# A change to a kernel

A Trainium2 kernel in raw Bass. Each change is traced through the code before it is run; then its result is given, and at the end why.

## The inputs

From the reference program:

~~~python
kernel_name = 'mk_xattn_ffn_d4_seqx_r8_94c0ba'
~~~

The reference program's inputs, by name, type and shape:

~~~text
x: float32 [32, 64, 128]
ctx_1024: float32 [32, 64, 128]
L0_xattn_ln1_g: float32 [128]
L0_xattn_ln1_b: float32 [128]
L0_xattn_ln2_g: float32 [128]
L0_xattn_ln2_b: float32 [128]
L0_xattn_Wq: float32 [128, 1024]
L0_xattn_Wkv: float32 [128, 2048]
L0_xattn_Wo: float32 [1024, 128]
L0_ffn_ln_gamma: float32 [128]
L0_ffn_ln_beta: float32 [128]
L0_ffn_fc1_q: int32 [128, 512]
L0_ffn_fc1_scales: float32 [1, 512]
L0_ffn_fc1_bias: float32 [512]
L0_ffn_fc2_q: int32 [512, 128]
L0_ffn_fc2_scales: float32 [4, 128]
L0_ffn_fc2_bias: float32 [128]
L1_xattn_Wq: float32 [128, 128]
L1_xattn_bq: float32 [128]
L1_xattn_Wk: float32 [128, 128]
L1_xattn_bk: float32 [128]
L1_xattn_Wv: float32 [128, 128]
L1_xattn_bv: float32 [128]
L1_xattn_Wo: float32 [128, 128]
L1_xattn_bo: float32 [128]
L1_ffn_w_r1: float32 [128, 32]
L1_ffn_b_r1: float32 [32]
L1_ffn_w_r2: float32 [32, 8]
L1_ffn_b_r2: float32 [8]
L1_ffn_w_h1: float32 [128, 32]
L1_ffn_b_h1: float32 [32]
L1_ffn_w_h2: float32 [32, 1]
L1_ffn_b_h2: float32 [1]
L1_ffn_expert_w1: float32 [8, 256, 64]
L1_ffn_expert_b1: float32 [8, 64]
L1_ffn_expert_w2: float32 [8, 64, 384]
L1_ffn_expert_b2: float32 [8, 384]
L1_ffn_w_s1: float32 [256, 64]
L1_ffn_b_s1: float32 [64]
L1_ffn_w_s2: float32 [64, 384]
L1_ffn_b_s2: float32 [384]
L1_ffn_shared_weight: float32 []
L1_ffn_w_f1: float32 [128, 256]
L1_ffn_b_f1: float32 [256]
L1_ffn_w_f2: float32 [256, 128]
L1_ffn_b_f2: float32 [128]
L1_ffn_integration_weight: float32 [128]
L1_ffn_mu: float32 [128]
L2_xattn_Wq: float32 [128, 128]
L2_xattn_bq: float32 [128]
L2_xattn_Wk: float32 [128, 128]
L2_xattn_bk: float32 [128]
L2_xattn_Wv: float32 [128, 128]
L2_xattn_bv: float32 [128]
L2_xattn_Wo: float32 [128, 128]
L2_xattn_bo: float32 [128]
L2_ffn_W_in: float32 [128, 512]
L2_ffn_b_in: float32 [512]
L2_ffn_W_out: float32 [512, 128]
L2_ffn_b_out: float32 [128]
L3_xattn_Wq: float32 [128, 128]
L3_xattn_bq: float32 [128]
L3_xattn_Wk: float32 [128, 128]
L3_xattn_bk: float32 [128]
L3_xattn_Wv: float32 [128, 128]
L3_xattn_bv: float32 [128]
L3_xattn_Wo: float32 [128, 128]
L3_xattn_bo: float32 [128]
L3_ffn_gate_w: float32 [8, 128]
L3_ffn_weight: float32 [8, 128, 128]
~~~

## The kernel

This version passes the check below. Parts that the changes do not touch are left out, as marked.

~~~python
from contextlib import ExitStack
import numpy as np
import concourse.bass as bass
from concourse import mybir
F32 = mybir.dt.float32
BF16 = mybir.dt.bfloat16
I32 = mybir.dt.int32
U32 = mybir.dt.uint32
ALU = mybir.AluOpType
ACT = mybir.ActivationFunctionType
AX = mybir.AxisListType
B, S, D = 32, 64, 128
P = 128
TILES = B * S // P
BANKS = 8
# ... lines 16 to 23 left out
E, HE = 8, 64
EC = E * HE // P
C1 = 512
MAGIC = 12582912.0
class At:
    def __init__(self, n, pair=None):
        self.n, self.pair = n, pair
    def __sub__(self, k):
        return At(self.n - k, self.pair)
    def times(self, a, b=0):
        v = a * self.n + b
        return v if self.pair is None else self.pair * (2 * a) + v
    def valid(self, tiles):
        return 0 <= self.n < tiles
class Banks:
    def __init__(self):
        self.count = [0] * BANKS
    def plan(self, order, tiles, last):
        fills = Fills({job: b if isinstance(b, tuple) else (b, b) for job, b, _ in order})
        for step in range(tiles + last):
            for job, _, lag in order:
                if 0 <= step - lag < tiles:
                    k = fills.banks[job][(step - lag) % 2]
                    fills.at[job, step - lag] = self.count[k]
                    self.count[k] += 1
        fills.per_pair = [sum((b[0] == k) + (b[1] == k) for b in fills.banks.values()) for k in range(BANKS)]
# ... lines 50 to 57 stand in the diff
        return fills
class Fills:
    def __init__(self, banks):
        self.at, self.banks, self.per_pair = {}, banks, None
    def bank(self, job, t):
        b = self.banks[job]
        return b[t.n] if isinstance(b, dict) else b[t.n % 2]
    def before(self, job, t, more=0):
        v = self.at[job, t.n] + more
        return v if t.pair is None else t.pair * self.per_pair[self.bank(job, t)] + v
def run_steps(engine, tiles, last, body):
    for n in range(tiles + last):
        body(At(n))
# ... lines 71 to 97 left out
def build(nc, A, out, stop=99):
    banks = Banks()
    ctx = ExitStack()
    with ctx:
# ... lines 102 to 123 left out
        def col(table, at, name, i=0, n=1):
# ... lines 125 to 159 left out
        ve = sb("ve", [P, 2, NORMS])
# ... lines 161 to 164 left out
        used = {"n": 0}
        def carve(n, start=None, dt=None):
            if start is not None:
                used["n"] = start
            a = arena[:, used["n"]:used["n"] + n]
            used["n"] += n
            assert used["n"] <= ARENA, used
            return a
# ... lines 173 to 179 left out
        full = [sem(f"bank_full{k}") for k in range(BANKS)]
        free = [sem(f"bank_free{k}") for k in range(BANKS)]
        def fill(pe, plan, job, t):
            pe.wait_ge(free[plan.bank(job, t)], plan.before(job, t, 1))
        def filled(eng, plan, job, t):
            eng.wait_ge(full[plan.bank(job, t)], plan.before(job, t, 1))
        def stored(eng, plan, job, t):
            eng.wait_ge(free[plan.bank(job, t)], plan.before(job, t, 2))
        pe_parts, act_parts, dve_parts, pool_parts, sp_parts = [], [], [], [], []
# ... lines 189 to 201 left out
        def sp_load_be2(sp):
            sp.wait_ge(zeroed, 1)
            for q in range(3):
                for n in range(2):
                    sp.dma_start(be2[32 * q + E * n:32 * q + E * (n + 1), n, :], A["b_e2"]).then_inc(loaded_be2, 16)
            sel = A["const"][0:E, slice(CONST["sel"][0], CONST["sel"][0] + EC * P)].rearrange("e (c h k) -> e c h k", c=EC, h=2)
            masks = sel32.rearrange("e (m h k) -> e m h k", m=len(MASKS), h=2)
            for n in range(2):
                for h in range(2):
                    sp.dma_start(masks[E * n:E * (n + 1), n:6:2, h, :], sel[:, 1 - h:EC - h, h, :]).then_inc(loaded_sel, 16)
                sp.dma_start(masks[E * n:E * (n + 1), 6, n, :], sel[:, n * (EC - 1), n, :]).then_inc(loaded_sel, 16)
# ... lines 213 to 215 left out
        def sp_load_w1f(sp):
            def put(name, src, rows=slice(0, P), a=0, width=None):
                s0, s1 = W1S[name][0], W1F[src][0]
                n = width or W1F[src][1]
                sp.dma_start(w1f[rows, s0 + a:s0 + a + n], A["w1f"][0:rows.stop - rows.start, s1:s1 + n]).then_inc(loaded_w1f, 16)
            x0 = W1S["e1x"][0]
            to = w1f[:, x0:x0 + 1024].rearrange("p (w c h k) -> p w c h k", w=2, c=EC, h=2)
            s0 = W1F["e1x"][0]
# ... lines 224 to 260 left out
        f1_derived_ready = sem("f1_derived_ready")
# ... lines 262 to 328 left out
        def dve_setup2(dve):
# ... lines 330 to 341 left out
            nc.vector.tensor_scalar(dv("sw"), dv("tanh"), 0.5, 0.5, ALU.mult, ALU.add).then_inc(f1_derived_ready, 1)
# ... lines 343 to 353 left out
            m.then_inc(f1_derived_ready, 1)
# ... lines 355 to 358 left out
        class Norm:
            def __init__(self, name, i):
                self.i, self.tiles = i, 0
                self.stats_done, self.var_done, self.eps_added, self.rstd_done, self.y_ready = (
                    sem(f"{name}_{x}") for x in ("stats", "var", "eps", "rstd", "y"))
# ... lines 364 to 366 left out
            def stats(self, dve, src, t, base):
                u, n = t.n % 2, t.times(1, base + 1)
                carry(dve, "dve")
                nc.vector.bn_stats(st[:, u, self.i, :], src).then_inc(self.stats_done, 1)
                dve.wait_ge(self.stats_done, n)
                carry(dve, "dve")
                nc.vector.bn_aggr(mv[:, u, self.i, :], st[:, u, self.i, :]).then_inc(self.var_done, 1)
            def root(self, pool, t, base):
                u, n = t.n % 2, t.times(1, base + 1)
                pool.wait_ge(self.var_done, n)
                pool.tensor_tensor(ve[:, u, self.i:self.i + 1], mv[:, u, self.i, 1:2], epsv[:, 0:1], ALU.add) \
                    .then_inc(self.eps_added, 1)
                pool.wait_ge(self.eps_added, n)
                pool.tensor_tensor(rstd[:, u, self.i:self.i + 1], ve[:, u, self.i:self.i + 1], epsv[:, 1:2], ALU.pow) \
                    .then_inc(self.rstd_done, 1)
            def apply(self, dve, src, t, base):
                u, n = t.n % 2, t.times(1, base + 1)
                dve.wait_ge(self.rstd_done, n)
                nc.vector.tensor_scalar(yln[:, u, self.i, :], src, mv[:, u, self.i, 0:1], rstd[:, u, self.i:self.i + 1],
                                        ALU.subtract, ALU.mult).then_inc(self.y_ready, 1)
# ... lines 387 to 395 left out
        def cols(table, t, n=P):
            return table[:, t.n * n:(t.n + 1) * n] if t.pair is None else table[:, bass.ds(t.times(n), n)]
        def xt(t):
            return cols(x_tok, t)
        class Tail:
# ... lines 401 to 410 left out
            def add(self, dve, t, job="out", scale=None, stats=True):
# ... lines 412 to 416 left out
                if scale is None:
                    nc.vector.tensor_tensor(xt(t), xt(t), ps(k, P), ALU.add).then_inc(free[k], 1)
# ... lines 419 to 423 left out
            def stats(self, dve, t, job="out"):
                stored(dve, self.plan, job, t)
                self.norm.stats(dve, xt(t), t, self.base)
            def root(self, pool, t):
                self.norm.root(pool, t, self.base)
            def turned(self, dve, t):
# ... lines 430 to 432 left out
                elif t.pair is not None:
                    dve.wait_ge(full[k], self.plan.before(self.job, t, 1 - self.plan.per_pair[k]))
            def apply(self, dve, t):
                if not self.double:
                    self.turned(dve, t)
                self.norm.apply(dve, xt(t), t, self.base)
            def add_bias(self, pool, t):
                n = len(self.bias)
                if n:
                    pool.wait_ge(self.norm.y_ready, t.times(1, self.base + 1))
                for k, b in enumerate(self.bias):
                    b = yln[:, t.n % 2, self.norm.i, :] if isinstance(b, str) else b
                    if k:
                        pool.wait_ge(self.bias_added, t.times(n, k))
                    carry(pool, "pool")
                    pool.tensor_tensor(xt(t), xt(t), b, ALU.add).then_inc(self.bias_added, 1)
            def stats2(self, dve, t):
                dve.wait_ge(self.norm.y_ready, t.times(1, self.base + 1))
# ... lines 451 to 456 left out
            def turn(self, pe, t):
                norm, base = (normB, self.base2) if self.double else (self.norm, self.base)
                k = self.plan.bank(self.job, t)
                fill(pe, self.plan, self.job, t)
                pe.wait_ge(norm.y_ready, t.times(1, base + 1))
                nc.tensor.transpose(ps(k, P), yln[:, t.n % 2, norm.i, :], ident).then_inc(full[k], 1)
            def store(self, act, t):
                k = self.plan.bank(self.job, t)
                filled(act, self.plan, self.job, t)
                if self.affine:
                    m = nc.scalar.activation(cols(lnT, t), ps(k, P), ACT.Identity, bias=vec(self.affine + "_b"),
                                             scale=vec(self.affine + "_g"))
                else:
                    m = nc.scalar.activation(cols(lnT, t), ps(k, P), ACT.Copy)
                m.then_inc(free[k], 1)
                if self.ready is not None:
                    stored(act, self.plan, self.job, t)
                    act.sem_inc(self.ready, 1)
        def lnT_of(eng, tail, t):
            if tail.ready is not None:
                eng.wait_ge(tail.ready, t.times(1, 1))
# ... lines 478 to 580 left out
        def a0_act(act, step):
# ... lines 582 to 605 left out
            if t.valid(TILES):
                u, k = t.n % 2, a0.bank("lat", t)
                filled(act, a0, "lat", t)
                nc.scalar.activation(kvT[:, u, :, 0:S], ps(k, P).rearrange("p (b k) -> p b k", b=2), ACT.Identity,
                                     bias=vec("ln1_b"), scale=vec("ln1_g"))
                nc.scalar.activation(kvT[:, u, :, S:P], ps(k, P, P).rearrange("p (b k) -> p b k", b=2), ACT.Identity,
                                     bias=vec("ln2_b"), scale=vec("ln2_g")).then_inc(free[k], 1)
# ... lines 613 to 640 left out
        def a0_dve(dve, step):
# ... lines 642 to 644 left out
            if t.valid(TILES):
                for b in range(2):
                    filled(dve, a0, f"s{b}a", t)
                    filled(dve, a0, f"s{b}b", t)
                    nc.vector.tensor_reduce(negmax0[:, b, :], psum[:, 2 * b:2 * b + 2, :].rearrange("p a (g k) -> p (a g) k", g=4),
                                            AX.X, ALU.max, negate=True).then_inc(a0_max, 1)
# ... lines 651 to 818 left out
        a1_ctile, a1_max, a1_exp, a1_rsum, a1_probs = (
            sem(f"a1_{x}") for x in ("ctile", "max", "exp", "rsum", "probs"))
# ... lines 821 to 868 left out
        def a1_act(act, step):
# ... lines 870 to 876 left out
            if t.valid(TILES):
# ... lines 878 to 882 left out
                nc.scalar.activation(qk1[:, u, 1, :], ps(k, P, P), ACT.Identity, bias=vec("a1_bk")).then_inc(free[k], 1)
# ... lines 884 to 891 left out
        def a1_dve(dve, step):
# ... lines 893 to 898 left out
            if t.valid(TILES):
                u, k = t.n % 2, a1.bank("s", t)
                filled(dve, a1, "s", t)
                nc.vector.tensor_reduce(sm1[:, u, 0:1], ps(k, P), AX.X, ALU.max, negate=True).then_inc(a1_max, 1)
# ... lines 903 to 943 left out
        TC = C1 // P
        N1 = B * S // C1
        SRC = ("s", "A", "B")
        ITER = range(2)
        ALPHA, BETA, GATE = range(3)
        SIDE = {"A": slice(0, HE), "B": slice(HE, P)}
        def turns():
            return [((0, 0), None, 1, None), ((1, 0), (0, 0), None, None), ((0, 1), (1, 0), None, None), ((1, 1), (0, 1), 2, None),
                    ((2, 0), (1, 1), 3, 0), ((3, 0), (2, 0), None, 1), ((2, 1), (3, 0), None, None), ((3, 1), (2, 1), None, None)]
        def pe_turn(new, old, routed, ended):
# ... lines 954 to 957 left out
            first = [] if new[0] or new[1] else [("R", 0, 0, None)]
            order = first + (at("O") if new[1] == 0 and new[0] else []) + at("H", 0) + at("H", 1)
# ... lines 960 to 975 left out
        def act_turn(new, old, routed, ended):
            def at(kind, arg=None):
                return [(kind, *new, arg)]
            def of(kind):
                return [(kind, *old, None)] if old else []
            first = [] if new[0] or new[1] else [("R", 0, 0, None)]
            order = first + (at("O") if new[1] == 0 and new[0] else []) + at("H", 0) + at("H", 1) + at("H", 2) + at("H", 3) + at("H", "s")
            order = order[:-2] + [("K", 0, 0, None)] + order[-2:] + [("R", 1, 0, None)] + at("O") + [("K", 1, 0, None)] if first else order
            order += of("F") + ([("R", routed, 0, None)] if routed and not first else []) + at("C", BETA)
            routing = [("K", routed, 0, None)] if routed and not first else []
            if new[1] == 0:
                order += of("ha") + at("D") + at("W") + routing + at("C", GATE)
            else:
                order += at("D") + routing + at("C", GATE) + of("ha") + at("C", ALPHA)
            return order
        def dve_turn(new, old, routed, ended):
            def at(kind, arg=None):
                return [(kind, *new, arg)]
            def of(kind):
                return [(kind, *old, None)] if old else []
            first = [] if new[0] or new[1] else [("L", 0, 0, None), ("K", 0, 0, None)]
            order = first
            for m in MASKS:
                order = order + at("M", m)
            if old and old[1] == 0:
                order += of("V")
            order += [("L", 1, 0, None), ("K", 1, 0, None)] if first else []
            order += at("err") + at("clamp") + ([("L", routed, 0, None)] if routed and not first else [])
            routing = [("K", routed, 0, None)] if routed and not first else []
            if new[1] == 0:
                order += of("G") + ([("Z", ended, 1, None)] if ended is not None else []) + at("S") + routing + at("U") + at("E")
# ... lines 1007 to 1016 stand in the diff
                return [f"h{it}{arg}"]
            if kind == "M":
                return [f"m{it}{arg}"]
            if kind == "B":
                return [f"c{it}A{arg}", f"c{it}B{arg}"]
            if kind == "X":
                return [f"c{it}s{p}" for p in shared_parts(it, arg)]
            return {"R": ["rh"], "L": ["lg"], "O": ["oh"], "W": ["cwA", "cwB"], "Z": ["xo"], "F": [f"hh{it}", f"f1{it}0", f"f1{it}1"],
# ... lines 1025 to 1034 stand in the diff
        f1_Hm = carve(2 * len(MASKS) * C1).rearrange("p (n k t) -> p n k t", n=2, k=len(MASKS))
        f1_bb = carve(2 * 3 * C1).rearrange("p (n s t) -> p n s t", n=2, s=3)
        f1_Hs = w0[:, 0:2 * C1].rearrange("p (n t) -> p n t", n=2)
        f1_cw = w0[:, 2 * C1:8 * C1].rearrange("p (n s t) -> p n s t", n=2, s=3)
        f1_tg = f1_H[:, :, 0:3, :]
        f1_ta = [sclA[:, 0:12, :].rearrange("p h d -> p (h d)").rearrange("p (s t) -> p s t", s=3),
                 prjB[:, 0:12, :].rearrange("p h d -> p (h d)").rearrange("p (s t) -> p s t", s=3)]
        f1_N = [sclA[:, 12:16, :].rearrange("p h d -> p (h d)"),
                prjB[:, 12:16, :].rearrange("p h d -> p (h d)")]
        f1_lg = sb("f1_lg", [P, 2, TC, E])
# ... lines 1045 to 1055 left out
        def s1(name):
# ... lines 1057 to 1062 left out
        def tiles_ready(eng, tail, t):
            eng.wait_ge(free[tail.plan.banks["lnt"][0]], t.times(TC, tail.plan.at["lnt", 0] + TC + 1))
        def w1(name, a=0, b=None, rows_=slice(0, P)):
            s0, n = W1S[name]
            return w1f[rows_, s0 + a:s0 + (n if b is None else b)]
        def f1_pe(pe, x):
            kind, c, it, arg = x
            t, n = At(c), c % 2
            X = lnT[:, c * C1:(c + 1) * C1]
# ... lines 1072 to 1074 left out
            if kind == "R":
                tiles_ready(pe, tail_a1, t)
                k = start("rh")
                nc.tensor.matmul(ps(k), w1("rh"), X, start=True, stop=True).then_inc(full[k], 1)
# ... lines 1079 to 1105 left out
            if kind == "M":
# ... lines 1107 to 1109 left out
                nc.tensor.matmul(ps(k), selb[:, MASKS.index(arg), :], f1_ohT[:, n, :], start=True, stop=True).then_inc(full[k], 1)
# ... lines 1111 to 1119 left out
            if kind == "X":
# ... lines 1121 to 1127 left out
                for s, p in zip("AB", shared_parts(it, arg)):
                    k, r = start(f"c{it}s{p}"), SIDE[s]
                    nc.tensor.matmul(ps(k), w1("s2", p * D, (p + 1) * D, r), f1_Hs[r, n, :], start=True, stop=True).then_inc(full[k], 1)
# ... lines 1131 to 1136 left out
                    nc.tensor.matmul(ps(k), w1("f1", j * P, (j + 1) * P), f1_N[n], start=True, stop=True).then_inc(full[k], 1)
# ... lines 1138 to 1153 left out
        def f1_act(act, x):
            kind, c, it, arg = x
# ... lines 1156 to 1159 left out
            if kind == "R":
                k = take("rh")
                nc.scalar.activation(f1_rb[:, n, :], psum[0:32, k, :], ACT.Gelu, bias=vec("b_r1")[0:32, :]).then_inc(free[k], 1)
# ... lines 1163 to 1165 left out
            if kind == "O":
                k = take("oh")
                nc.scalar.activation(f1_ohT[:, n, :], psum[0:96, k, :].bitcast(BF16)[:, 0:C1], ACT.Copy).then_inc(free[k], 1)
# ... lines 1169 to 1172 left out
            if kind == "H":
                k = take(f"h{it}{arg}")
                o, b = (f1_Hs[:, n, :], col(v1f, VECS, "b_s1")) if arg == "s" else (f1_H[:, n, arg, :], be1[:, arg:arg + 1])
                nc.scalar.activation(o, ps(k), ACT.Gelu, bias=b).then_inc(free[k], 1)
            if kind == "C":
                jobs = [("A", arg), ("B", arg)] + [("s", p) for p in shared_parts(it, arg)]
                for s, p in jobs:
# ... lines 1180 to 1183 left out
                    else:
                        o = f1_tg[:, n, i, :] if p == GATE else f1_ta[n][:, i, :]
                        bias = (dv("hbg") if p == GATE else dv("hba")) if s == "s" else 0.0
                        m = nc.scalar.activation(o, ps(k), ACT.Tanh, bias=bias, scale=0.5)
                    m.then_inc(free[k], 1)
            if kind == "D":
                act.preload_act_table_set("natural_log_exp_and_others")
                act.wait_ge(f1_clamped[n], nth(c, 2, it + 1))
                nc.scalar.activation(f1_lb[:, n, :, :], f1_lb[:, n, :, :], ACT.Exp).then_inc(f1_exped[n], 1)
                act.wait_ge(f1_exped[n], nth(c, 2, it + 1))
                nc.scalar.activation(f1_lb[:, n, :, :], f1_lb[:, n, :, :], ACT.Ln, bias=1.0).then_inc(f1_log[n], 1)
                act.preload_act_table(ACT.Gelu)
            if kind == "F":
                k, r = take(f"hh{it}"), SIDE["B"]
                nc.scalar.activation(f1_bb[r, n, 0, :], psum[r, k, :], ACT.Gelu, bias=col(v1f, VECS, "b_h1")[r, :]).then_inc(free[k], 1)
                for j in range(2):
                    k = take(f"f1{it}{j}")
                    nc.scalar.activation(f1_bb[:, n, 1 + j, :], ps(k), ACT.Gelu, bias=vec("b_f1", j)).then_inc(free[k], 1)
            if kind == "ha":
# ... lines 1203 to 1205 left out
                nc.scalar.activation(f1_lb[:, n, 0, :], ps(k), ACT.Tanh, bias=dv("hbh2"), scale=0.5).then_inc(free[k], 1)
        def f1_dve(dve, x, chain):
            kind, c, it, arg = x
            t, n = At(c), c % 2
            X = lnT[:, c * C1:(c + 1) * C1]
# ... lines 1211 to 1255 left out
            if kind == "M":
# ... lines 1257 to 1259 left out
                nc.vector.tensor_tensor(f1_Hm[:, n, MASKS.index(arg), :], f1_H[:, n, j, :], ps(k), ALU.mult).then_inc(free[k], 1)
# ... lines 1261 to 1280 left out
            if kind == "E":
                o, err = (lb, f1_N[n]) if it else (tg, f1_V[:, n, :])
# ... lines 1283 to 1306 left out
            if kind == "G":
# ... lines 1308 to 1312 left out
                stored(dve, f1, f"f2{it}", t)
                stored(dve, f1, f"ha{it}", t)
                link(nc.vector.scalar_tensor_tensor(out=lb[:, 1, :], in0=lb[:, 0, :], scalar=1.0, in1=lb[:, 1, :], op0=ALU.add, op1=ALU.mult))
                nc.vector.tensor_tensor(X, X, lb[:, 1, :], ALU.add).then_inc(f1_x[n], 1)
            if kind == "Z":
                k = f1.bank("xo", t)
                filled(dve, f1, "xo", t)
                nc.vector.tensor_tensor(cols(x_tok, t, C1), cols(x_tok, t, C1), ps(k), ALU.add).then_inc(free[k], 1)
        def f1_dve_setup(dve):
            dve.wait_ge(f1_derived_ready, 1)
# ... lines 1323 to 1343 stand in the diff
        pe_parts.append(f1_pe_run)
        act_parts.append(f1_act_run)
        dve_parts.append(f1_dve_run)
        def f1_over(eng):
            for c in range(N1 - 2, N1):
                stored(eng, f1, "xo", At(c))
        def sp_load_later(sp):
            f1_over(sp)
            for name, dst, src in LATER:
# ... lines 1353 to 1387 stand in the diff
                        fill(pe, a, f"s{i}", t)
                        for b in range(2):
                            nc.tensor.matmul(psum[b * S:(b + 1) * S, a.bank(f"s{i}", t), 0:QUAD * S], identb[r, r], m23b[r, n - 2, 0:QUAD * S],
                                             start=True, stop=False)
                    stored(pe, a, "qk", t)
                    pe.wait_ge(spread, t.times(1, 1))
                    for i in range(4):
                        r, k = slice(i * 32, (i + 1) * 32), a.bank(f"s{i}", t)
                        for b in range(2):
# ... lines 1397 to 1407 stand in the diff
                        for r in range(2):
                            w = wgt(n, "v").rearrange("p (g q c) -> p g q c", q=2, c=DH2)[:, :, r, :]
# ... lines 1410 to 1423 stand in the diff
                        fill(pe, a, f"t{i}", t)
                        for j in range(4):
# ... lines 1426 to 1439 stand in the diff
                    for i in range(2):
                        stored(pe, a, f"t{i}", t)
                    for g in range(HALF):
                        for b in range(2):
# ... lines 1444 to 1451 stand in the diff
                    fill(pe, a, "qk", t)
# ... lines 1453 to 1467 stand in the diff
                        act.wait_ge(a_built, 2 * (n - 1))
                    if t.n >= 2:
                        filled(act, a, "av", t - 2)
                    for r in range(2):
                        rows_ = slice(r * S, (r + 1) * S)
# ... lines 1473 to 1526 stand in the diff
                    dve.wait_ge(maxed, t.times(1, 1))
                    for i in range(4):
# ... lines 1529 to 1544 stand in the diff
                    dve.wait_ge(inverted, t.times(1, 1))
# ... lines 1546 to 1559 stand in the diff
                        pool.wait_ge(a_half, 2 * (n - 1))
                    if t.n >= 2:
# ... lines 1562 to 1583 stand in the diff
                dve.wait_ge(a_half, 2 * (n - 1) - 1)
# ... lines 1585 to 1597 stand in the diff
        used["n"] = 0
        hid2 = carve(FC * B * S).rearrange("p (c t) -> p c t", c=FC)
        hq2 = carve(2 * FC * P).rearrange("p (u c t) -> p u c t", u=2, c=FC)
        hr2 = carve(2 * FC * P).rearrange("p (u c t) -> p u c t", u=2, c=FC)
        win2 = carve(F0)
        win2t, wout2 = (mat(w2f, W2F, name).rearrange("p (c k) -> p c k", c=FC) for name in ("in", "out"))
        small, n_small = pack([("win_inv", FC), ("win_scale", FC), ("wout_inv", FC), ("wout_scale", FC), ("gelu", FC),
                               ("x_max", 1), ("x_all", 1), ("x_scale", 1), ("x_inv", 1),
                               ("h_maxes", FC * CHUNKS), ("h_max", 1), ("h_all", 1), ("h_scale", 1), ("h_inv", 1)])
        small2 = sb("small2", [P, n_small])
        def sm(name, i=0, n=None):
            s0, w = small[name]
# ... lines 1610 to 1643 left out
        def f2_dve_first(dve):
            def link(m):
                f2_link(dve, m)
            def top(name, plan, job, done):
                k = plan.bank(job, T0)
                filled(dve, plan, job, T0)
                nc.vector.tensor_reduce(sm(name)[0:1, :], psum[0:1, k, 0:P], AX.X, ALU.max).then_inc(done, 1)
                dve.wait_ge(done, 1)
# ... lines 1652 to 1661 left out
            nc.vector.tensor_reduce(sm("x_max"), lnT[:, :], AX.X, ALU.max, apply_absolute_value=True).then_inc(f2_xmax, 1)
# ... lines 1663 to 1680 left out
            nc.vector.tensor_reduce(sm("h_max"), sm("h_maxes"), AX.X, ALU.max).then_inc(f2_hmax, 1)
# ... lines 1682 to 1684 left out
        def f2_pe_first(pe):
            def all_largest(name, plan, own, top, job, job_all):
                pe.wait_ge(own, 1)
# ... lines 1688 to 1700 left out
            for i in range(CHUNKS):
                pe.wait_ge(f2_xq, i + 1)
                for c in range(FC):
                    k = f2h.bank(f"h{i}{c}", T0)
                    fill(pe, f2h, f"h{i}{c}", T0)
                    nc.tensor.matmul(ps(k), win2[:, c * P:(c + 1) * P], lnT[:, i * C1:(i + 1) * C1], start=True, stop=True).then_inc(full[k], 1)
# ... lines 1707 to 1731 left out
        def f2_act(act, step):
            t = step
            if t.valid(TILES):
# ... lines 1735 to 1738 left out
                nc.scalar.activation(hr2[:, t.n % 2, :, :], h, ACT.Identity, bias=MAGIC, scale=sm("h_scale")).then_inc(f2_rounded, 1)
# ... lines 1740 to 1787 left out
        f3_step, f3_gap, f3_exp, f3_weights, f3_pair, f3_y, f3_chain, f3_added = (
            sem(f"f3_{x}") for x in ("step", "gap", "exp", "weights", "pair", "y", "chain", "added"))
# ... lines 1790 to 1807 left out
        def f3_act(act):
            def exps(g):
                act.wait_ge(f3_gap, g + 1)
                nc.scalar.activation(ex3[:, slice(*G3[g])], gap3[:, slice(*G3[g])], ACT.Exp).then_inc(f3_exp, 1)
# ... lines 1812 to 1823 left out
        def f3_dve(dve):
# ... lines 1825 to 1829 left out
            def weights(g):
# ... lines 1831 to 1834 left out
                nc.vector.tensor_copy(lg3[:, r, :], ps(k, n_ * E, a * E)).then_inc(free[k], 1)
# ... lines 1836 to 1872 left out
        def f3_pool(pool):
            for n in range(TILES):
# ... lines 1875 to 1882 left out
                pool.tensor_tensor(xt(At(n)), sum3[:, u, :], y3[:, u, :], ALU.add).then_inc(f3_added, 1)
# ... lines 1884 to 1950 left out
    x0, a1, f1, a2, a3 = "L0_xattn_", "L1_xattn_", "L1_ffn_", "L2_xattn_", "L3_xattn_"
# ... lines 1952 to 1994 left out
~~~

## The check

Each version is built for the chip and then run in the instruction-level simulator with its race detector on. The run must end, and the outputs must be finite and agree with the reference within bounds. A version can fail by a data race, a semaphore race, a deadlock, NaN or inf, wrong values, a read of memory that it has not written, or a refusal by the build. The simulator fills memory that was never written with NaN and refuses most reads of bytes that still belong to an earlier tile.

## Change 1, to the kernel above

~~~diff
--- before.py
+++ after.py
@@ -50,8 +50,7 @@
         return fills
     def plan_jobs(self, jobs):
         fills = Fills({})
-        for i, (job, n) in enumerate(jobs):
-            k = i % BANKS
+        for job, n, k in jobs:
             fills.banks.setdefault(job, {})[n] = k
             fills.at[job, n] = self.count[k]
             self.count[k] += 1
@@ -1007,10 +1006,36 @@
             else:
                 order += at("S") + routing + of("G") + at("U") + at("E") + at("P")
             return order
-        def finish(engine):
-            a, b = N1 - 2, N1 - 1
-            return {"pe": [("Z", a, 1, None), ("F", b, 1, None), ("ha", b, 1, None), ("G", b, 1, None), ("Z", b, 1, None)],
-                    "act": [("F", b, 1, None), ("ha", b, 1, None)], "dve": [("Z", a, 1, None), ("G", b, 1, None), ("Z", b, 1, None)]}[engine]
+        LAST, PREV = N1 - 1, N1 - 2
+        def of_last(kind, arg=None):
+            return (kind, LAST, 1, arg)
+        def of_prev(kind):
+            return (kind, PREV, 1, None)
+        PE_END = [of_last("B", BETA), of_last("X", BETA), of_last("B", GATE), of_last("X", GATE), ("lnt0", 0), ("lnt0", 1),
+                  of_last("B", ALPHA), of_last("X", ALPHA), of_prev("ha"), of_prev("G"), ("qk", 0), ("qk", 1), ("s", 0), ("v", 0),
+                  of_last("F"), ("v", 1), ("lnt0", 2), of_last("ha"), ("s", 1), ("qk", 2), ("lnt0", 3), of_last("G"), of_prev("Z"),
+                  ("t", 0), ("qk", 3), ("lnt0", 4), of_last("Z")]
+        ACT_END = [of_last("C", BETA), of_last("D"), of_last("C", GATE), ("lnt0", 0), ("lnt0", 1), of_last("C", ALPHA), of_prev("ha"),
+                   ("qk", 0), ("qk", 1), ("v", 0), of_last("F"), ("v", 1), ("lnt0", 2), of_last("ha"), ("exp table", 0), ("qk", 2), ("lnt0", 3),
+                   ("s", 0), ("t", 0), ("qk", 3), ("lnt0", 4)]
+        DVE_END = [of_last("err"), of_last("clamp"), ("own", 0), ("own", 1), of_last("S"), ("apply", 0), ("apply", 1), of_last("U"), of_last("E"),
+                   of_last("P"), of_prev("G"), ("max", 0), ("own", 2), ("s", 0), ("apply", 2), ("own", 3), ("max", 1), ("s", 1),
+                   ("apply", 3), of_last("G"), of_prev("Z"), ("own", 4), ("apply", 4), of_last("Z")]
+        POOL_END = [("root", 0), ("root", 1), ("own", 0), ("own", 1), ("km", 0), ("km", 1), ("root", 2), ("own", 2), ("root", 3), ("km", 2),
+                    ("own", 3), ("root", 4), ("km", 3), ("own", 4)]
+        END_BANKS = {("ha1", PREV): 7, ("f21", PREV): 4, ("hh1", LAST): 5, ("f110", LAST): 6, ("f111", LAST): 7, ("ha1", LAST): 4,
+                     ("f21", LAST): 6, ("xo", PREV): 4, ("xo", LAST): 4}
+        ATT_BANKS = {"s0": 0, "s1": 1, "s2": 2, "s3": 3, "lnt": 4, "v": 6, "ot": 7, "t1": 5, "t0": 4, "out": 7, "av": 6, "qk": 7, "lnt0": 5}
+        ATT_PE = [("s", 4), ("lnt", 9), ("v", 5), ("ot", 7), ("t", 5), ("out", 7), ("av", 6), ("qk", 2), ("lnt0", 1)]
+        ATT_ACT = [("lnt", 9), ("v", 5), ("ot", 7), ("t", 5), ("qk", 2), ("lnt0", 1), ("s", 4)]
+        ATT_DVE = [("own", 0), ("max", 4), ("tail", 8), ("add", 7), ("s", 4), ("rsum", 6), ("stats", 7), ("av", 6), ("apply", 0)]
+        ATT_POOL = [("root", 0), ("km", 2), ("tail", 7), ("bias", 8), ("own", 1)]
+        ATT_LAST = 9
+        def att_steps(order, done=()):
+            return [x for step in range(TILES + ATT_LAST) for x in ((kind, step - lag) for kind, lag in order)
+                    if 0 <= x[1] < TILES and x not in done]
+        def att_outputs(kind):
+            return {"s": ["s0", "s1", "s2", "s3"], "t": ["t1", "t0"]}.get(kind, [kind])
         def outputs(x):
             kind, c, it, arg = x
             if kind == "H":
@@ -1025,10 +1050,22 @@
                     "ha": [f"ha{it}"], "G": [f"f2{it}"]}[kind]
         def shared_parts(it, p):
             return {BETA: (BETA, GATE), GATE: (ALPHA,) if it else (), ALPHA: ()}[p]
-        pe_order = [x for turn in turns() for x in pe_turn(*turn)] + finish("pe")
-        act_order = [x for turn in turns() for x in act_turn(*turn)] + finish("act")
-        dve_order = [x for turn in turns() for x in dve_turn(*turn)] + finish("dve")
-        f1 = banks.plan_jobs([(job, x[1]) for x in pe_order for job in outputs(x)])
+        def until(order, end):
+            return order[:order.index(end[0])] + end
+        pe_order = until([x for turn in turns() for x in pe_turn(*turn)], PE_END)
+        act_order = until([x for turn in turns() for x in act_turn(*turn)], ACT_END)
+        dve_order = until([x for turn in turns() for x in dve_turn(*turn)], DVE_END)
+        a2_pe, a2_act, a2_dve, a2_pool = (att_steps(order, done) for order, done in (
+            (ATT_PE, pe_order), (ATT_ACT, act_order), (ATT_DVE, dve_order), (ATT_POOL, POOL_END)))
+        a2_pool = POOL_END + a2_pool
+        f1_jobs = []
+        pe_order_first = sum(len(outputs(x)) if len(x) == 4 else 1 for x in pe_order[:pe_order.index(of_prev("ha"))])
+        for x in pe_order + a2_pe:
+            for job in outputs(x) if len(x) == 4 else att_outputs(x[0]):
+                k = END_BANKS.get((job, x[1]), ATT_BANKS.get(job))
+                turning = len(f1_jobs) < pe_order_first
+                f1_jobs.append((job, x[1], len(f1_jobs) % BANKS if turning or k is None else k))
+        f1 = banks.plan_jobs(f1_jobs)
         used["n"] = 0
         f1_V = carve(2 * C1).rearrange("p (n t) -> p n t", n=2)
         f1_H = carve(2 * EC * C1).rearrange("p (n c t) -> p n c t", n=2, c=EC)
@@ -1323,21 +1360,32 @@
             nc.vector.memset(f1_oh, 0.0)
             for n in range(2):
                 nc.vector.tensor_scalar(f1_cw[:, n, 0, :], f1_cw[:, n, 0, :], 0.0, dv("sw"), ALU.mult, ALU.add)
+        first_tiles = {}
         def f1_pe_run(pe):
             pe.wait_ge(loaded_w1f, 16 * W1F_LOADS)
             pe.wait_ge(f1_derived_ready, 2)
             for x in pe_order:
-                f1_pe(pe, x)
+                if len(x) == 2:
+                    first_tiles["pe"](pe, *x)
+                else:
+                    f1_pe(pe, x)
         def f1_act_run(act):
             act.wait_ge(f1_derived_ready, 1)
             act.wait_ge(loaded_w1f, 16 * W1F_LOADS)
             act.preload_act_table(ACT.Gelu)
             for x in act_order:
-                f1_act(act, x)
+                if len(x) == 2:
+                    first_tiles["act"](act, *x)
+                else:
+                    f1_act(act, x)
         def f1_dve_run(dve):
             chain = [0]
             f1_dve_setup(dve)
+            first_tiles["build"](dve)
             for x in dve_order:
+                if len(x) == 2:
+                    first_tiles["dve"](dve, *x)
+                    continue
                 f1_dve(dve, x, chain)
                 if x in (("K", 1, 0, None), ("M", 1, 0, MASKS[-1])):
                     f2_dve_weights(dve, x[0] == "M")
@@ -1353,35 +1401,36 @@
                 sp.dma_start(dst, src).then_inc(loaded[name], 16)
         sp_parts.append(sp_load_later)
         HALF = H2 // 2
-        used["n"] = 0
+        used["n"] = 10 * C1
         QUAD = H2 // 4
         km = carve(2 * 2 * QUAD * S).rearrange("p (u b h k) -> p u b h k", u=2, b=2, h=QUAD)
         qT2 = carve(2 * P).rearrange("p (u q) -> p u q", u=2)
         kT2 = carve(2 * P).rearrange("p (u k) -> p u k", u=2)
         e2 = carve(2 * H2 * S).rearrange("p (u h k) -> p u h k", u=2, h=H2)
         pT2 = carve(2 * HALF * P).rearrange("p (u g q) -> p u g q", u=2, g=HALF)
-        Vx = carve(2 * 2 * HALF * 18).rearrange("p (u g c) -> p u g c", u=2, c=18)
         o2 = carve(2 * D).rearrange("p (u d) -> p u d", u=2)
         oT2 = carve(P)
         rs2 = carve(2 * H2).rearrange("p (u h) -> p u h", u=2)
         max2 = carve(2 * H2).rearrange("p (u h) -> p u h", u=2)
+        assert used["n"] <= 24 * C1, used
+        used["n"] = 30 * C1
+        Vx = carve(2 * 2 * HALF * 18).rearrange("p (u g c) -> p u g c", u=2, c=18)
         head8 = carve(HALF)
         head4 = carve(QUAD)
         a_cleared, a_half, a_built = sem("a_cleared"), sem("a_half"), sem("a_built")
         def attention(n, before, bias, own=None):
-            late = 0 if own is None else 2
-            jobs = [("s0", 0, 2), ("s1", 1, 2), ("s2", 2, 2), ("s3", 3, 2), ("lnt", 4, 7), ("v", 6, 3), ("ot", 7, 5), ("t1", 5, 3), ("t0", 4, 3),
-                    ("out", 7, 5), ("av", 6, 4), ("qk", 7, 0)]
-            jobs = [(job, k, lag + late) for job, k, lag in jobs] + ([("lnt0", 5, 1)] if late else [])
-            a = banks.plan(jobs, TILES, 7 + late)
+            late = own is not None
+            if late:
+                a = f1
+            else:
+                a = banks.plan_jobs([(job, t, ATT_BANKS[job]) for kind, t in att_steps(ATT_PE) if kind != "lnt0" for job in att_outputs(kind)])
             if late:
                 before = Tail(a, own, job="lnt0", norm=normF)
             tail = Tail(a, bias)
             spread, maxed, exped, inverted = (sem(f"a{n}_{x}") for x in ("spread", "max", "exp", "rsum"))
-            def on_pe(pe, first):
-                step = first - late
-                t = step - 2
-                if t.valid(TILES):
+            def on_pe(pe, kind, n_tile):
+                t = At(n_tile)
+                if kind == "s":
                     u = t.n % 2
                     for i in range(4):
                         r = slice(i // 2 * S, (i // 2 + 1) * S)
@@ -1397,11 +1446,9 @@
                             m = nc.tensor.matmul(psum[b * S:(b + 1) * S, k, 0:QUAD * S], qT2[r, u, b * S:(b + 1) * S],
                                                  km[r, u, b, :, :].rearrange("p h k -> p (h k)"), start=False, stop=True)
                         m.then_inc(full[k], 1)
-                t = step - 7
-                if t.valid(TILES):
+                if kind == "lnt":
                     tail.turn(pe, t)
-                t = step - 3
-                if t.valid(TILES):
+                if kind == "v":
                     k = a.bank("v", t)
                     fill(pe, a, "v", t)
                     for b in range(2):
@@ -1410,14 +1457,12 @@
                             m = nc.tensor.matmul(psum[r * S:(r + 1) * S, k, b * S:(b + 1) * S], cT[:, t.n * P + b * S:t.n * P + (b + 1) * S],
                                                  w, start=True, stop=True)
                     m.then_inc(full[k], 1)
-                t = step - 5
-                if t.valid(TILES):
+                if kind == "ot":
                     k = a.bank("ot", t)
                     fill(pe, a, "ot", t)
                     stored(pe, a, "av", t)
                     nc.tensor.transpose(ps(k, P), o2[:, t.n % 2, :], ident).then_inc(full[k], 1)
-                t = step - 3
-                if t.valid(TILES):
+                if kind == "t":
                     pe.wait_ge(exped, t.times(1, 1))
                     for i in (1, 0):
                         k = a.bank(f"t{i}", t)
@@ -1426,14 +1471,12 @@
                             h = i * HALF + 2 * j
                             m = nc.tensor.transpose(ps(k, P, j * P), e2[:, t.n % 2, h:h + 2, :].rearrange("p h k -> p (h k)"), ident)
                         m.then_inc(full[k], 1)
-                t = step - 5
-                if t.valid(TILES):
+                if kind == "out":
                     k = a.bank("out", t)
                     fill(pe, a, "out", t)
                     stored(pe, a, "ot", t)
                     nc.tensor.matmul(ps(k, D), oT2, wgt(n, "o"), start=True, stop=True).then_inc(full[k], 1)
-                t = step - 4
-                if t.valid(TILES):
+                if kind == "av":
                     u, k = t.n % 2, a.bank("av", t)
                     fill(pe, a, "av", t)
                     stored(pe, a, "v", t)
@@ -1444,8 +1487,7 @@
                             m = nc.tensor.matmul(psum[b * S:(b + 1) * S, k, g * 18:(g + 1) * 18], pT2[:, u, g, b * S:(b + 1) * S],
                                                  Vx[:, u, b * HALF + g, :], start=True, stop=True)
                     m.then_inc(full[k], 1)
-                t = step
-                if t.valid(TILES):
+                if kind == "qk":
                     k = a.bank("qk", t)
                     if t.n == 0:
                         have(pe, "cT")
@@ -1453,15 +1495,15 @@
                     nc.tensor.matmul(ps(k, P, P), wgt(n, "k"), cols(cT, t), start=True, stop=True)
                     lnT_of(pe, before, t)
                     nc.tensor.matmul(ps(k, P), wgt(n, "q"), cols(lnT, t), start=True, stop=True).then_inc(full[k], 1)
-                if late and (first - 1).valid(TILES):
-                    before.turn(pe, first - 1)
-            def on_act(act, first):
-                step = first - late
-                t = step - 7
-                if t.valid(TILES):
+                if kind == "lnt0":
+                    before.turn(pe, t)
+            def on_act(act, kind, n_tile):
+                t = At(n_tile)
+                if kind == "exp table":
+                    act.preload_act_table(ACT.Exp)
+                if kind == "lnt":
                     tail.store(act, t)
-                t = step - 3
-                if t.valid(TILES):
+                if kind == "v":
                     u, k = t.n % 2, a.bank("v", t)
                     filled(act, a, "v", t)
                     if t.n == 0:
@@ -1473,54 +1515,46 @@
                         m = nc.scalar.activation(Vx[rows_, u, :, r * 9:r * 9 + DH2],
                                                  ps(k, D)[rows_, :].rearrange("p (g c) -> p g c", c=DH2), ACT.Copy)
                     m.then_inc(free[k], 1)
-                t = step - 5
-                if t.valid(TILES):
+                if kind == "ot":
                     k = a.bank("ot", t)
                     filled(act, a, "ot", t)
                     nc.scalar.activation(oT2, ps(k, P), ACT.Copy).then_inc(free[k], 1)
-                t = step - 3
-                if t.valid(TILES):
+                if kind == "t":
                     u = t.n % 2
                     for i in (1, 0):
                         k = a.bank(f"t{i}", t)
                         filled(act, a, f"t{i}", t)
                         nc.scalar.activation(pT2[:, u, 4 * i:4 * i + 4, :], ps(k), ACT.Copy).then_inc(free[k], 1)
-                t = step
-                if t.valid(TILES):
+                if kind == "qk":
                     u, k = t.n % 2, a.bank("qk", t)
                     filled(act, a, "qk", t)
                     if t.n >= 2:
                         filled(act, a, "s3", t - 2)
                     nc.scalar.activation(kT2[:, u, :], ps(k, P, P), ACT.Identity, bias=vec(f"a{n}_bk"))
                     nc.scalar.activation(qT2[:, u, :], ps(k, P), ACT.Identity, bias=bqs[:, n - 1:n], scale=DH2 ** -0.5).then_inc(free[k], 1)
-                if late and (first - 1).valid(TILES):
-                    before.store(act, first - 1)
-                t = step - 2
-                if t.valid(TILES):
+                if kind == "lnt0":
+                    before.store(act, t)
+                if kind == "s":
                     for i in range(4):
                         stored(act, a, f"s{i}", t)
                     nc.scalar.activation(e2[:, t.n % 2, :, :], e2[:, t.n % 2, :, :], ACT.Exp).then_inc(exped, 1)
-            def on_dve(dve, first):
-                step = first - late
-                if late and first.valid(TILES):
-                    if first.n == 0:
-                        f1_over(dve)
-                    before.norm.stats(dve, xt(first), first, before.base)
-                t = step - 2
-                if t.valid(TILES):
+            def on_dve(dve, kind, n_tile):
+                t = At(n_tile)
+                if kind == "own":
+                    if t.n % TC == 0:
+                        stored(dve, f1, "xo", At(t.n // TC))
+                    before.norm.stats(dve, xt(t), t, before.base)
+                if kind == "max":
                     u = t.n % 2
                     for i in range(4):
                         filled(dve, a, f"s{i}", t)
                     s = psum[:, 0:4, 0:QUAD * S].rearrange("p a (h k) -> p a h k", k=S)
                     nc.vector.tensor_reduce(max2[:, u, :], s, AX.X, ALU.max).then_inc(maxed, 1)
-                t = step - 6
-                if t.valid(TILES):
+                if kind == "tail":
                     tail.apply(dve, t)
-                t = step - 5
-                if t.valid(TILES):
+                if kind == "add":
                     tail.add(dve, t, stats=False)
-                t = step - 2
-                if t.valid(TILES):
+                if kind == "s":
                     u = t.n % 2
                     if t.n >= 2:
                         filled(dve, a, "t0", t - 2)
@@ -1529,16 +1563,13 @@
                         h = slice(i * QUAD, (i + 1) * QUAD)
                         nc.vector.tensor_tensor(e2[:, u, h, :], ps(i, QUAD * S).rearrange("p (h k) -> p h k", h=QUAD),
                                                 max2[:, u, h].unsqueeze(2).to_broadcast((P, QUAD, S)), ALU.subtract).then_inc(free[i], 1)
-                t = step - 4
-                if t.valid(TILES):
+                if kind == "rsum":
                     filled(dve, a, "av", t)
                     o = ps(a.bank("av", t), H2 * 9).rearrange("p (h c) -> p h c", c=9)
                     nc.vector.reciprocal(rs2[:, t.n % 2, :], o[:, :, DH2]).then_inc(inverted, 1)
-                t = step - 5
-                if t.valid(TILES):
+                if kind == "stats":
                     tail.stats(dve, t)
-                t = step - 4
-                if t.valid(TILES):
+                if kind == "av":
                     u, k = t.n % 2, a.bank("av", t)
                     if t.n >= 2:
                         filled(dve, a, "ot", t - 2)
@@ -1546,14 +1577,13 @@
                     o = ps(k, H2 * 9).rearrange("p (h c) -> p h c", c=9)
                     nc.vector.tensor_tensor(o2[:, u, :].rearrange("p (h c) -> p h c", c=DH2), o[:, :, 0:DH2],
                                             rs2[:, u, :].unsqueeze(2).to_broadcast((P, H2, DH2)), ALU.mult).then_inc(free[k], 1)
-                if late and first.valid(TILES):
-                    before.apply(dve, first)
-            def on_pool(pool, first):
-                step = first - late
-                if late and first.valid(TILES):
-                    before.root(pool, first)
-                t = step
-                if t.valid(TILES):
+                if kind == "apply":
+                    before.apply(dve, t)
+            def on_pool(pool, kind, n_tile):
+                t = At(n_tile)
+                if kind == "root":
+                    before.root(pool, t)
+                if kind == "km":
                     u = t.n % 2
                     stored(pool, a, "qk", t)
                     if t.n == 0:
@@ -1562,22 +1592,18 @@
                         filled(pool, a, "s3", t - 2)
                     pool.tensor_tensor(km[:, u, :, :, :], kT2[:, u, :].rearrange("p (b k) -> p b k", b=2).unsqueeze(2).to_broadcast((P, 2, QUAD, S)),
                                        head4.unsqueeze(1).unsqueeze(3).to_broadcast((P, 2, QUAD, S)), ALU.mult).then_inc(spread, 1)
-                t = step - 5
-                if t.valid(TILES):
+                if kind == "tail":
                     tail.root(pool, t)
-                t = step - 6
-                if t.valid(TILES):
+                if kind == "bias":
                     tail.add_bias(pool, t)
-                if late and (first - 1).valid(TILES):
-                    before.add_bias(pool, first - 1)
+                if kind == "own":
+                    before.add_bias(pool, t)
             def pool_clear(pool):
                 if n == 2:
-                    f1_over(pool)
+                    pool.wait_ge(f1_derived_ready, 2)
                     pool.wait_ge(crow_ready, 2)
                 pool.memset(Vx.rearrange("p u g c -> p (u g c)"), 0.0).then_inc(a_cleared, 1)
             def dve_build(dve):
-                if n == 2:
-                    f1_over(dve)
                 dve.wait_ge(a_cleared, n - 1)
                 head = mat(const, CONST, "head")
                 nc.vector.tensor_tensor(head8, head[:, 0:HALF], head[:, HALF:H2], ALU.add).then_inc(a_half, 1)
@@ -1585,13 +1611,19 @@
                 nc.vector.tensor_tensor(head4, head8[:, 0:QUAD], head8[:, QUAD:HALF], ALU.add).then_inc(a_half, 1)
                 nc.vector.tensor_copy(Vx.rearrange("p u g (r c) -> p (u g) r c", c=9)[:, :, :, DH2],
                                       mat(const, CONST, "half").unsqueeze(1).to_broadcast((P, 4 * HALF, 2))).then_inc(a_built, 2)
-            pe_parts.append(lambda e: run_steps(e, TILES, 7 + late, lambda s: on_pe(e, s)))
-            act_parts.append(lambda e: e.preload_act_table(ACT.Exp))
-            act_parts.append(lambda e: run_steps(e, TILES, 7 + late, lambda s: on_act(e, s)))
-            dve_parts.append(dve_build)
-            dve_parts.append(lambda e: run_steps(e, TILES, 7 + late, lambda s: on_dve(e, s)))
+            if late:
+                first_tiles["pe"], first_tiles["act"], first_tiles["dve"], first_tiles["build"] = on_pe, on_act, on_dve, dve_build
+            def run(e, on, order):
+                for kind, t in order:
+                    on(e, kind, t)
+            pe_parts.append(lambda e: run(e, on_pe, a2_pe if late else att_steps(ATT_PE)))
+            if not late:
+                act_parts.append(lambda e: e.preload_act_table(ACT.Exp))
+                dve_parts.append(dve_build)
+            act_parts.append(lambda e: run(e, on_act, a2_act if late else att_steps(ATT_ACT)))
+            dve_parts.append(lambda e: run(e, on_dve, a2_dve if late else att_steps(ATT_DVE)))
             pool_parts.append(pool_clear)
-            pool_parts.append(lambda e: run_steps(e, TILES, 7 + late, lambda s: on_pool(e, s)))
+            pool_parts.append(lambda e: run(e, on_pool, a2_pool if late else att_steps(ATT_POOL)))
             return tail
         tail_a2 = attention(2, None, [mat(rows, ROWS, "f2_bo")], own=[crow[:, 0, :]])
         CHUNKS = B * S // C1
~~~

### Trace

1. The hunks in diff order.
 - `plan_jobs` takes (job, tile, bank) triples.
 - `finish` is replaced by PE_END, ACT_END, DVE_END and POOL_END, the bank maps, the ATT_* orders, `att_steps` and `att_outputs`.
 - The orders are cut by `until`; `a2_*` and one joint `f1` plan are formed.
 - The f1 run functions dispatch two-element items to `first_tiles`; DVE calls "build" early.
 - The arena start becomes `10 * C1`; Vx, head8 and head4 go to `30 * C1`.
 - `attention` takes `a = f1` when late, else a `plan_jobs` plan.
 - `on_pe`, `on_act`, `on_dve` and `on_pool` select by kind instead of by step. `pool_clear` and `dve_build` lose `f1_over`. The parts run lists of (kind, tile).

2. Arena. EC = 4, so f1_V is 0..2 C1 and f1_H is 2..10 C1. With seven masks f1_Hm is 10..24 C1 and f1_bb is 24..30 C1. With H2 = 16, HALF = 8 and QUAD = 4, the new buffers take 1024 + 256 + 256 + 2048 + 2048 + 256 + 128 + 32 + 32 = 6080 elements from 5120. They end at 11200, below 12288, so the assert holds. Vx has 576 elements from 15360. ARENA is left out, so that limit cannot be formed.

3. Does a2 overwrite f1_Hm while `B` still reads it? PE_END puts `of_last("B", ALPHA)` before `("qk", 0)`. ACT writes kT2 and qT2 after `filled(act, a, "qk", t)`. The Trainium skill's tensor engine page says matmuls start and complete in program order, so the last Hm read is complete by then. Pool writes km after `stored(pool, a, "qk", t)`, and DVE writes e2 after the full counts of the s banks. This closes.

4. Banks at the joint. ha PREV 7, f2 PREV 4, qk0 7, qk1 7, s0 0..3, v0 6, then F 5, 6, 7, v1 6, lnt0(2) 5, ha LAST 4. Bank 6 for f110 needs ACT `("v", 0)`, which ACT_END has before `of_last("F")`. Bank 7 for f111 needs ACT qk1, also before it. Then qk2 7, lnt0(3) 5, G 6 and xo PREV 4. In t, t1 on bank 5 needs ACT lnt0(3), and t0 on bank 4 needs DVE `of_prev("Z")`; DVE_END has that after apply 3 and `of_last("G")`. PE issued both operands earlier. Then lnt0(4) 5 needs ACT t 0, and xo LAST 4 needs the same. No cycle.

5. Pool at the joint: km 0 and km 1 follow own 0 and own 1. km 2 needs qk2, which needs ACT lnt0(2), hence apply 2, hence root 2. Root 2 precedes km 2. Root 4 needs own 4 on DVE, after Z PREV. Z PREV on PE follows s1 and qk2, neither of which needs root 4. This closes. In the remainder, own t (lag 1) precedes km t (lag 2), so the x_tok update still comes before the chain to `add`.

6. The `done` filter: step 5 of a2_pe offers s 1, v 0, t 0, qk 3 and lnt0 4, all done. Step 6 gives s 2, t 1, qk 4 and lnt0 5. DVE step 5 leaves own 5 and apply 5. No item is doubled or dropped for a2.

7. Early loads. `sp_load_later` still waits `f1_over(sp)`, while PE now needs `have(pe, "cT")` before xo LAST. Whether cT is in LATER is left out. The producer of `crow_ready`, for which pool and so DVE's "build" now wait early, is left out too. Neither is used for the verdict.

8. The other call of `attention`. The branches `if not late:`, the waits in n (`a_cleared, n - 1`, `a_half, 2 * (n - 1)`) and the matmul operand `m23b[r, n - 2]` describe a second layer, n = 3, without `own`. Its call is in omitted text. Its `before` cannot be None, since `lnT_of(pe, before, t)` reads `tail.ready`; it is the tail that produced lnT for that layer.

9. What did the removed guards do? The old code had `if late and (first - 1).valid(TILES): before.turn(pe, first - 1)`, `if late and first.valid(TILES)` around `before.norm.stats` and `before.apply`, and the same before `before.store`, `before.root` and `before.add_bias`. The new code has only `if kind == "lnt0": before.turn(pe, t)` and `if kind == "own": ...`. Does the order drop those kinds for n = 3? The plan does: `for kind, t in att_steps(ATT_PE) if kind != "lnt0"`. The runs do not: `run(e, on_pe, a2_pe if late else att_steps(ATT_PE))`. With `done=()`, `att_steps` keeps every `("lnt0", t)`, and ATT_DVE and ATT_POOL keep own, apply and root.

10. Run it for n = 3. PE step 0 has nothing. Step 1 has `("lnt0", 0)`: `before.turn(pe, At(0))` uses the previous tail's own plan. `fill` waits for a free count that was passed when that tail turned its tile 0, and `norm.y_ready` likewise. Both waits fall through. PE transposes yln into the previous lnt bank once more, with nothing waiting for ACT's last read of that bank (tile 15, or 14 if banks alternate). It also increments `full[k]` outside any plan.

11. DVE step 0, `("own", 0)`: bn_stats writes st; `dve.wait_ge(self.stats_done, n)` with n = base + 1 is already met from the first use, so bn_aggr reads st without a wait that covers its writer. The Trainium skill's VectorE page says that the DRAIN does not make a same-engine read after write safe. Pool's `("root", 0)` passes `var_done` at once as well: it reads mv while DVE writes it, and its second op reads ve through an `eps_added` wait that is already met. DVE's apply passes an old `rstd_done` and reads rstd against Pool's write.

12. Could `own` be given for n = 3 instead? Then `a = f1`, and the second call replaces `first_tiles["pe"]` and its peers before the parts run, so the f1 tail would run layer 3 code. That is no rescue either. ACT's `before.store` for n = 3 likewise rewrites lnT columns from a bank that may hold another job, and adds to `free[k]`.

13. Weighing. The a2 interleave holds on the printed lines. The removed `late` guards leave layer 3 repeating the previous tail's statistics, root, apply, transposes and stores behind waits that old counts already meet. The waits are too low rather than too high, so instructions proceed instead of stopping. The first thing met is unordered access to st, mv, ve, rstd or the lnt bank. The shifted full and free counts (a semaphore race) and wrong numbers come behind it. The forecast is a data race.

Verdict before the run: it fails with a data race (chance of passing: 7 in 100).

### Result

The version failed with a data race.

~~~text
RaceCondition: Single-core race (core 0)
READ(ve) without proper synchronization with prior op WRITE(ve) which is Pool instruction #526, but this READ is only synchronized with Pool instructions through #522.
Prior Instruction I-13477 :  PL TensorTensor wait:S[norm_var]>=65 out=[dt.float32@ve_set:[[10, 128], [1, 1]]] in=[dt.float32@mv_set+1:[[20, 128], [1, 1]], dt.float32@epsv_set:[[2, 128], [1, 1]]] op=AluOpType.add  update:S[norm_eps]++1
Current Instruction I-13479 :  PL TensorTensor wait:S[norm_eps]>=65 out=[dt.float32@rstd_set:[[10, 128], [1, 1]]] in=[dt.float32@ve_set:[[10, 128], [1, 1]], dt.float32@epsv_set+1:[[2, 128], [1, 1]]] op=AluOpType.pow  update:S[norm_rstd]++1
~~~

## Trying a fix

Steps 9 to 11 found this fault: `run` gives the second attention the `root` items of ATT_POOL. Writer `I-13477` and reader `I-13479` are `before.root` again; `norm_var` and `norm_eps` at 65 are old counts. `own`, `apply` and `lnt0` repeat likewise, so `run` must skip all four unless `late`.

~~~diff
--- before.py
+++ after.py
@@ -1616,5 +1616,6 @@
             def run(e, on, order):
                 for kind, t in order:
-                    on(e, kind, t)
+                    if late or kind not in ("root", "own", "apply", "lnt0"):
+                        on(e, kind, t)
             pe_parts.append(lambda e: run(e, on_pe, a2_pe if late else att_steps(ATT_PE)))
             if not late:
~~~

For n = 3 the skipped kinds leave exactly the old work: relative lags are unchanged, and the bank plan already omits `lnt0`. Tail normalisation uses the distinct kinds `tail`, `stats`, `bias` and `lnt`, so none is lost. The late attention keeps every item. Risks remain in the moved arena buffers beside the f2 buffers and in omitted consumers of the plans. The first message came late in the program, which favours a pass. Chance of passing: 85 in 100.

The patched version passed the check.

The run confirms that skipping `root`, `own`, `apply` and `lnt0` outside `late` clears the race; the patched version was not run on a chip. The patch cures the fault by removing the repeated work, adds no wait and gives up nothing of the change. That the moved buffers lie safely beside the f2 buffers rests partly on left-out lines. The plan's filter of `lnt0` is separate but agrees with the new test in `run`.

## Why change 1 failed

The rule is from the message and the code: a wait orders a read after a write only where its count cannot be reached before that write is done. Here old increments had already reached it. Before the change, `if late and first.valid(TILES)` and its peers kept these lines out of a layer without `own`.

For the ve pair alone, both Pool ops cover the same 128 partitions, so it may be harmless on a chip. The `bn_stats` to `bn_aggr` pair is the kind the VectorE page measures as a hazard, so a chip would likely be harmed (not run).

The trace in hindsight. The forecast was right. Step 9 decided it, and step 11 named the reported pair: the second Pool op reading ve behind an `eps_added` wait already met.

Step 6 is false where it says "Step 6 gives s 2, t 1, qk 4 and lnt0 5": with lag 6, `("av", 0)` is emitted there too.

Step 8 inferred the second call and its `before` from omitted text; the message bears it out, and so does the pass once that layer skips the four kinds. Step 7 left the cT and `crow_ready` order open; the patched version keeps those lines and passes. The further faults that the trace expected behind the race, the shifted full and free counts and the repeated stores, were never reported, and the patched version no longer makes them.

To carry over. When step guards conditional on a mode are replaced by a shared order list, expand that list for every caller. Check that each excluded kind stays excluded, since repeated work passes cumulative waits at once.
